# A change to a kernel

A Trainium2 kernel in Tile for eight cores. Each change is traced through the code before it is run; then its result is given, and at the end why.

## The inputs

From the reference program:

~~~python
kernel_name = 'mk_sandwich_d1_jaxref_r8_1efdc5'
~~~

The reference program's inputs, by name, type and shape, before any split over the cores:

~~~text
L0_attn_in_sequence_bwc: bfloat16 [2, 2048, 128]
L0_attn_projection_1nck: bfloat16 [1, 16, 128, 8]
L0_attn_halves: bfloat16 [16, 28]
L0_attn_diagonals_nk: bfloat16 [16, 8]
L0_attn_mixer_w: bfloat16 [128, 128]
L0_attn_mixer_b: bfloat16 [128]
L0_ffn_gate_w: bfloat16 [8, 128]
L0_ffn_beta: bfloat16 [8]
L0_ffn_gate_proj_w: bfloat16 [8, 128, 256]
L0_ffn_up_proj_w: bfloat16 [8, 128, 256]
L0_ffn_down_proj_w: bfloat16 [8, 256, 128]
L0_ffn_shared_gate_w: bfloat16 [1, 128, 256]
L0_ffn_shared_up_w: bfloat16 [1, 128, 256]
L0_ffn_shared_down_w: bfloat16 [1, 256, 128]
~~~

## The kernel

This version passes the check below.

~~~python
from contextlib import ExitStack
import ml_dtypes
import numpy as np
import concourse.bass as bass
from concourse import mybir
from concourse.libnrt import PhysicalAddress, get_dma_mask_from_physical
from concourse.replica_groups import logical_to_physical_core_id
A = mybir.AluOpType
F = mybir.ActivationFunctionType
X = mybir.AxisListType.X
bf = mybir.dt.bfloat16
f32 = mybir.dt.float32
E = mybir.EngineType
EPS = 1e-5
KSEL = 3
CHUNKS = ((0,), (1,), (2,), (3,))
NC = len(CHUNKS)
TIE = 1e-6
def input_shard_spec():
    return {"L0_attn_in_sequence_bwc": ("core_a", ("core_b", "hbm"), None)}
def _consts():
    mask = np.kron(np.eye(16), np.ones((8, 8))).astype(np.float32)
    sym = np.zeros((8, 8, 36), np.float32)
    iu, ju = np.triu_indices(8, 1)
    for n, (i, j) in enumerate(zip(iu, ju)):
        sym[i, j, n] = 1
        sym[j, i, n] = 1
    for d in range(8):
        sym[d, d, 28 + d] = 1
    sym = np.tile(sym.reshape(8, 288), (16, 1))
    tie = np.tile(-TIE / 2 * np.arange(8, dtype=np.float32), (128, 1))
    s3 = np.zeros((128, 2), np.float32)
    s3[:, 1] = 1
    s3[1] = (1, -1)
    return np.concatenate([mask, sym, tie, s3], 1).astype(ml_dtypes.bfloat16)
def kernel(tc, ins, outs):
    nc = tc.nc
    x = ins["L0_attn_in_sequence_bwc"]
    out = outs[0]
    c1_d = nc.inline_tensor(_consts(), name="c1")
    V, S, P, T = nc.vector, nc.scalar, nc.gpsimd, nc.tensor
    mm = T.matmul
    with ExitStack() as es:
        sb = es.enter_context(tc.sbuf_pool(name="sb", bufs=1))
        wk = es.enter_context(tc.sbuf_pool(name="wk", bufs=2))
        fw = {
            n: es.enter_context(tc.sbuf_pool(name="f" + n, bufs=b)) for n, b in (("sg", 19), ("hh", 6), ("xet", 8))
        }
        psg = es.enter_context(tc.psum_pool(name="psg", bufs=2))
        psu = es.enter_context(tc.psum_pool(name="psu", bufs=2))
        psm = es.enter_context(tc.psum_pool(name="psm", bufs=2))
        psa = es.enter_context(tc.psum_pool(name="psa", bufs=1))
        es.enter_context(tc.manual_schedule(engines={E.PE, E.DVE, E.Activation, E.SP, E.Pool}))
        def pst(tag, shape, dt=f32):
            pool = {"pg": psg, "pu": psu, "pm": psm, "aa": psa, "ab": psa}[tag]
            return pool.tile(shape, dt, name=tag)
        def sbt(shape, dt, name):
            return sb.tile(shape, dt, name=name)
        def bc(ap, n):
            return ap.rearrange("p (t o) -> p t o", o=1).to_broadcast([128, ap.shape[1], n])
        xs = sbt([128, 4, 128], bf, "xs")
        nc.sync.dma_start(out=xs[:, 0:2], in_=x[0, 0:256].rearrange("(p t) c -> p t c", t=2))
        q = sbt([128, 16, 8], bf, "q")
        nc.sync.dma_start(out=q[:], in_=ins["L0_attn_projection_1nck"][0].rearrange("n c k -> c n k"))
        for i in range(2):
            nc.sync.dma_start(
                out=xs[64 * i : 64 * i + 64, 2:4],
                in_=x[0, 256:512].rearrange("(j a i) c -> i a j c", j=2, i=2)[i],
            )
        c1t = sbt([128, 426], bf, "c1t")
        nc.sync.dma_start(out=c1t[:], in_=c1_d[:, :])
        msk, sym, tie, s3 = c1t[:, 0:128], c1t[:, 128:416], c1t[:, 416:424], c1t[0:3, 424:426]
        hd = sbt([128, 36], bf, "hd")
        hv = ins["L0_attn_halves"][:, :].rearrange("n (o i) -> n o i", o=1).to_broadcast([16, 8, 28])
        dv = ins["L0_attn_diagonals_nk"][:, :].rearrange("n (o i) -> n o i", o=1).to_broadcast([16, 8, 8])
        nc.sync.dma_start(out=hd[:, 0:28], in_=hv)
        nc.sync.dma_start(out=hd[:, 28:36], in_=dv)
        gwt = sbt([128, 8], bf, "gwt")
        nc.sync.dma_start(out=gwt[:], in_=ins["L0_ffn_gate_w"][:, :].rearrange("e c -> c e"))
        wm = sbt([128, 128], bf, "wm")
        nc.sync.dma_start(out=wm[:], in_=ins["L0_attn_mixer_w"][:, :])
        bcol = sbt([128, 1], bf, "bcol")
        nc.sync.dma_start(out=bcol[:], in_=ins["L0_attn_mixer_b"][:].rearrange("(c o) -> c o", o=1))
        betat = sbt([128, 8], bf, "betat")
        nc.sync.dma_start(out=betat[:], in_=ins["L0_ffn_beta"][:].partition_broadcast(128))
        wg = sbt([128, 9, 256], bf, "wg")
        wu = sbt([128, 9, 256], bf, "wu")
        wd = sbt([128, 9, 2, 128], bf, "wd")
        nc.sync.dma_start(out=wg[:, 8], in_=ins["L0_ffn_shared_gate_w"][0])
        nc.sync.dma_start(out=wu[:, 8], in_=ins["L0_ffn_shared_up_w"][0])
        nc.sync.dma_start(out=wd[:, 8], in_=ins["L0_ffn_shared_down_w"][0].rearrange("(p j) h -> p j h", j=2))
        def load_experts(w, name, h):
            e = slice(h * 4, h * 4 + 4)
            pat = "e (p j) h -> p e j h" if w is wd else "e h m -> h e m"
            kw = {"j": 2} if w is wd else {}
            return nc.sync.dma_start(out=w[:, e], in_=ins[f"L0_ffn_{name}_proj_w"][e].rearrange(pat, **kw))
        warm = sbt([128, 128], bf, "warm")
        V.memset(warm[:], 0.5)
        idf = sbt([128, 128], f32, "idf")
        V.memset(idf[:], 0.0)
        P.affine_select(
            out=idf[:], in_=idf[:], compare_op=A.not_equal, fill=1.0, base=0,
            pattern=[[-1, 128]], channel_multiplier=1,
        )
        dum = sbt([128, 2], f32, "dum")
        V.memset(dum[:], 1.0)
        epst = sbt([128, 1], f32, "epst")
        V.memset(epst[:], EPS)
        nhalf = sbt([128, 2], f32, "nhalf")
        V.memset(nhalf[:], -0.5)
        S.activation(dum[:, 0:1], dum[:, 1:2], F.Sqrt)
        pid = nc.vector.partition_id()
        base = (pid // 4) * 4
        idt = sbt([128, 128], bf, "idt")
        V.tensor_copy(idt[:], idf[:])
        idb = idt[:]
        jg = sbt([128, 144], bf, "jg")
        V.tensor_scalar(jg[:, 0:128], idf[:], -1.0 / 128, None, A.add)
        jc = jg[:, 0:128]
        def keep_warm(tile, n):
            for _ in range(n):
                mm(tile, warm[:], warm[:], start=True, stop=True)
        dt0 = pst("ab", [128, 128])
        keep_warm(dt0[:], 18)
        sall = sbt([128, 8, 8], f32, "sall")
        och = [sbt([128, len(ts), 128], bf, f"och{c}") for c, ts in enumerate(CHUNKS)]
        every = [sbt([(128, 64)[c // 2], 8, 1 + c // 2, 128], bf, f"ev{c}") for c in range(NC)]
        cc = es.enter_context(
            tc.collective(
                replica_groups=[list(range(8))], shared_outs=[sall[:]] + [ev[:] for ev in every], sems=1 + NC
            )
        )
        xt = sbt([128, 4, 128], bf, "xt")
        st = sbt([128, 4, 6], f32, "st")
        mv = sbt([128, 4, 2], f32, "mv")
        for h in range(2):
            px = pst("pm", [128, 2, 128], bf)
            for i in range(2):
                T.transpose(px[:, i], xs[:, 2 * h + i], idb)
            if h == 0:
                S.copy(xt[:, 0:2], px[:])
                keep_warm(dt0[:], 5)
                qf = q[:].rearrange("c n k -> c (n k)")
                pq = pst("pu", [128, 128])
                mm(pq[:], jc, qf, start=True, stop=True)
                qhl = sbt([128, 2, 128], bf, "qhl")
                S.copy(qhl[:, 0], pq[:])
                pqt = pst("pu", [128, 128])
                mm(pqt[:], qf, jc, start=True, stop=True)
        S.copy(xt[:, 2:4], px[:])
        m1, v1 = mv[:, :, 0], mv[:, :, 1]
        v1e = sbt([128, 4], f32, "v1e")
        rr1 = sbt([128, 4], f32, "rr1")
        for h in range(2):
            ts = slice(2 * h, 2 * h + 2)
            V.bn_stats(st[:, 2 * h], xs[:, 2 * h])
            if h:
                V.tensor_tensor(qhl[:, 1], pq[:], qhl[:, 0], A.subtract)
            V.bn_stats(st[:, 2 * h + 1], xs[:, 2 * h + 1])
            for t in (2 * h, 2 * h + 1):
                V.bn_aggr(mv[:, t], st[:, t])
            V.tensor_scalar(v1e[:, ts], v1[:, ts], EPS, None, A.add)
            V.reciprocal(rr1[:, ts], v1e[:, ts])
        r1 = sbt([128, 4], f32, "r1")
        sd1 = sbt([128, 4], f32, "sd1")
        for ts in (slice(0, 2), slice(2, 4)):
            S.activation(r1[:, ts], rr1[:, ts], F.Sqrt)
        mp = sbt([128, 8, 36], bf, "mp")
        P.tensor_tensor(
            mp[:],
            sym.rearrange("p (j i) -> p j i", j=8),
            hd[:].rearrange("p (o i) -> p o i", o=1).to_broadcast([128, 8, 36]),
            A.mult,
        )
        pz = [pst("pg", [128, 2, 128]), pst("pg", [128, 1, 128]), pst("aa", [128, 1, 128])]
        zs = sbt([128, 4, 128], bf, "zs")
        for p, ts in zip((pz[:1], pz[1:]), ((0, 1), (2, 3))):
            for k in range(2):
                for t in ts:
                    mm(
                        p[(t - ts[0]) % len(p)][:, t if t < 2 else 0], xt[:, t], qhl[:, k],
                        start=(k == 0 and t != 1), stop=(k == 1 and t != 0),
                    )
        V.tensor_tensor(zs[:, 0:2], pz[0][:], bc(r1[:, 0:2], 128), A.mult)
        S.activation(zs[:, 2], pz[1][:, 0], F.Copy, scale=r1[:, 2:3])
        V.tensor_scalar(zs[:, 3], pz[2][:, 0], r1[:, 3:4], None, A.mult)
        S.activation(sd1[:], v1e[:], F.Sqrt)
        qct = sbt([128, 128], f32, "qct")
        S.copy(qct[:], pqt[:])
        sd3 = sbt([128, 4, 3], bf, "sd3")
        P.tensor_copy(sd3[:, :, 0], sd1[:])
        P.tensor_copy(sd3[:, :, 1], sd3[:, :, 0])
        P.tensor_tensor(sd3[:, :, 2], sd1[:], sd3[:, :, 0], A.subtract)
        keep_warm(dt0[:], 6)
        pt = pst("pm", [128, 128])
        for t in range(4):
            mm(pt[:], zs[:, t], zs[:, t], start=(t == 0), stop=(t == 3))
        keep_warm(dt0[:], 8)
        m8 = sbt([128, 8], f32, "m8")
        V.tensor_reduce(m8[:], mp[:], X, A.add)
        tm = sbt([128, 128], f32, "tm")
        V.tensor_tensor(tm[:], pt[:], msk, A.mult)
        sc = sbt([128, 8], f32, "sc")
        V.tensor_reduce(sc[:], tm[:].rearrange("p (n l) -> p l n", n=16), X, A.add)
        mbd = sbt([128, 16, 8], f32, "mbd")
        P.tensor_tensor(
            mbd[:],
            msk.rearrange("p (n l) -> p n l", n=16),
            m8[:].rearrange("p (o l) -> p o l", o=1).to_broadcast([128, 16, 8]),
            A.mult,
        )
        inc = cc.remote_dma_broadcast_einops(
            sall[:], sc[:], remote_sem=cc.sems[0], repeat="R p f -> S p R f"
        )
        cc.wait_inc(cc.sems[0], inc, acquire=[sall[:]])
        pgc = pst("pu", [128, 8])
        mm(pgc[:], jc, gwt[:], start=True, stop=True)
        S.activation(jg[:, 128:136], pgc[:], F.Copy, scale=0.5)
        V.scalar_tensor_tensor(jg[:, 136:144], pgc[:], 0.5, jg[:, 128:136], A.mult, A.subtract)
        keep_warm(dt0[:], 4)
        e1 = sbt([128, 4], f32, "e1")
        P.tensor_scalar(e1[:], v1e[:], EPS, None, A.mult)
        bt = sbt([128, 8], f32, "bt")
        V.scalar_tensor_tensor(bt[:], betat[:], 0.5, tie, A.mult, A.add)
        pqm = pst("pu", [128, 128])
        mm(pqm[:], mbd[:].rearrange("p n l -> p (n l)"), qct[:], start=True, stop=True)
        keep_warm(dt0[:], 5)
        qmt = sbt([128, 128], f32, "qmt")
        S.copy(qmt[:], pqm[:])
        pw = pst("pu", [128, 136])
        mm(pw[:], wm[:], jg[:, 0:136], start=True, stop=False)
        mm(pw[:, 128:136], wm[:], jg[:, 136:144], start=False, stop=True)
        wma = sbt([128, 136], f32, "wma")
        S.copy(wma[:], pw[:])
        pb = pst("pu", [3, 136])
        s3f = sbt([3, 2], f32, "s3f")
        P.tensor_copy(s3f[:], s3)
        bh = sbt([3, 136], bf, "bh")
        b3c = bcol[:].to_broadcast([128, 3])
        mm(pb[:], b3c, jg[:, 0:136], start=True, stop=False)
        mm(pb[:, 128:136], b3c, jg[:, 136:144], start=False, stop=True)
        keep_warm(dt0[:], 3)
        S.copy(bh[:], pb[:])
        ssum = sbt([128, 8], f32, "ssum")
        ssum_i = V.tensor_reduce(ssum[:], sall[:, bass.ds(base, 4), :].rearrange("p r l -> p l r"), X, A.add)
        for h in range(2):
            for w, name in ((wg, "gate"), (wu, "up"), (wd, "down")):
                tc.add_manual_dep(
                    load_experts(w, name, h).ins,
                    ssum_i.ins.name,
                    mybir.DependencyInfo(mybir.DependencyClass.Sync, mybir.DependencyReason.DATA),
                    reason="exchange first",
                )
        sbd = sbt([128, 16, 8], f32, "sbd")
        V.tensor_tensor(
            sbd[:],
            msk.rearrange("p (n l) -> p n l", n=16),
            ssum[:].rearrange("p (o l) -> p o l", o=1).to_broadcast([128, 16, 8]),
            A.mult,
        )
        bs = sbt([3, 136], f32, "bs")
        V.tensor_scalar(bs[:], bh[:], s3f[:, 1:2], None, A.mult)
        b3 = sbt([3, 136], bf, "b3")
        V.scalar_tensor_tensor(b3[:], pb[:], s3f[:, 0:1], bs[:], A.mult, A.add)
        pv = pst("pm", [128, 136])
        mm(pv[:], sbd[:].rearrange("p n l -> p (n l)"), wma[:], start=True, stop=True)
        vv = sbt([128, 136], f32, "vv")
        S.copy(vv[:], pv[:])
        psd = pst("aa", [3, 4, 128], bf)
        for t in range(4):
            T.transpose(psd[:, t], sd3[:, t], idb)
        keep_warm(dt0[:], 3)
        sdt = sbt([3, 4, 128], bf, "sdt")
        S.copy(sdt[:], psd[:])
        pw2 = pst("pm", [128, 136])
        mm(pw2[:], qmt[:], vv[:], start=True, stop=True)
        keep_warm(dt0[:], 3)
        pu_ = [pst(t, [128, 128]) for t in ("pg", "pu", "aa", "ab")]
        for t in range(4):
            mm(pu_[t][:], sdt[:, t], b3[:, 0:128], start=True, stop=False)
        pxg = pst("pg", [128, 4, 8])
        for t in range(4):
            for k in range(2):
                mm(
                    pxg[:, t], xt[:, t], jg[:, 128 + 8 * k : 136 + 8 * k],
                    start=(t == 0 and k == 0), stop=(t == 3 and k == 1),
                )
        w2 = sbt([128, 2, 136], bf, "w2")
        S.copy(w2[:, 0], pw2[:])
        xg = sbt([128, 4, 8], f32, "xg")
        S.copy(xg[:], pxg[:])
        V.tensor_tensor(w2[:, 1], pw2[:], w2[:, 0], A.subtract)
        pug = pst("pm", [128, 4, 8])
        for k in range(2):
            for t in range(4):
                mm(pu_[t][:], xt[:, t], w2[:, k, 0:128], start=False, stop=(k == 1))
        for t in range(4):
            for k in range(2):
                mm(pug[:, t], xt[:, t], w2[:, k, 128:136], start=(t == 0 and k == 0), stop=False)
        for t in range(4):
            mm(pug[:, t], sdt[:, t], b3[:, 128:136], start=False, stop=(t == 3))
        dt1 = pst("pu", [128, 128])
        keep_warm(dt1[:], 38)
        ss = sbt([128, 4], f32, "ss")
        c2 = sbt([128, 4], f32, "c2")
        def square(t):
            ja = wk.tile([128, 128], f32, name="ja")
            S.activation(ja[:], pu_[t][:], F.Square, accum_out=ss[:, t : t + 1])
        def cov(t):
            jb = wk.tile([128, 128], f32, name="jb")
            V.scalar_tensor_tensor(
                jb[:], pu_[t][:], 1.0 / 64, xs[:, t], A.mult, A.mult, accum_out=c2[:, t : t + 1]
            )
        for f, ts in ((square, (0, 1)), (cov, (2, 3)), (square, (2, 3)), (cov, (0, 1))):
            for t in ts:
                f(t)
        t4 = {n: sbt([128, 4], f32, n) for n in ("a4", "ra", "g1", "g2", "p4", "v3", "rv", "r2", "r3")}
        r4s = {n: sbt([128, 4, 8], f32, n) for n in ("lg", "lh", "lr", "lb", "mx", "sel", "th")}
        r2, r3 = t4["r2"], t4["r3"]
        y1 = sbt([128, 4, 128], f32, "y1")
        x2 = sbt([128, 4, 128], bf, "x2")
        def make_y1(t):
            V.scalar_tensor_tensor(y1[:, t], pu_[t][:], r2[:, t : t + 1], xs[:, t], A.mult, A.add)
        V.scalar_tensor_tensor(t4["a4"][:], ss[:], 1.0 / 128, e1[:], A.mult, A.add)
        V.reciprocal(t4["ra"][:], t4["a4"][:])
        S.activation(r2[:], t4["ra"][:], F.Sqrt)
        V.scalar_tensor_tensor(t4["g1"][:], ss[:], 1.0 / 128, t4["ra"][:], A.mult, A.mult)
        V.tensor_tensor(t4["g2"][:], t4["g1"][:], v1e[:], A.add)
        V.tensor_tensor(t4["p4"][:], c2[:], r2[:], A.mult)
        V.tensor_tensor(r4s["lh"][:], pug[:], bc(r2[:], 8), A.mult)
        V.tensor_tensor(t4["v3"][:], t4["p4"][:], t4["g2"][:], A.add)
        V.tensor_tensor(r4s["lg"][:], r4s["lh"][:], xg[:], A.add)
        V.reciprocal(t4["rv"][:], t4["v3"][:])
        S.activation(r3[:], t4["rv"][:], F.Sqrt)
        S.activation(dum[:, 0:1], dum[:, 1:2], F.Silu)
        def make_x2(eng, t):
            eng.tensor_scalar(x2[:, t], y1[:, t], m1[:, t : t + 1], r3[:, t : t + 1], A.subtract, A.mult)
        xb = [None] * NC
        def make_xb(c):
            ts = CHUNKS[c]
            pxt = pst("pm", [128, len(ts), 128], bf)
            for i, t in enumerate(ts):
                T.transpose(pxt[:, i], x2[:, t], idb)
            if c == 0:
                keep_warm(dt1[:], 9)
            xb[c] = sbt([128, len(ts), 128], bf, f"xb{c}")
            (V.tensor_copy if c < 2 else S.copy)(xb[c][:], pxt[:])
        cw = sbt([128, 4, 8], bf, "cw")
        make_y1(0)
        make_x2(V, 0)
        V.tensor_tensor(r4s["lr"][:], r4s["lg"][:], bc(r3[:], 8), A.mult)
        S.activation(r4s["th"][:], r4s["lr"][:], F.Tanh)
        make_y1(1)
        make_x2(P, 1)
        V.tensor_tensor(
            r4s["lb"][:], r4s["lr"][:], bt[:].rearrange("p (o e) -> p o e", o=1).to_broadcast([128, 4, 8]), A.add
        )
        make_xb(0)
        for t in range(4):
            V.max(r4s["mx"][:, t], r4s["lb"][:, t])
        V.tensor_tensor(r4s["sel"][:], r4s["lb"][:], r4s["mx"][:, :, 1:2].to_broadcast([128, 4, 8]), A.is_ge)
        V.scalar_tensor_tensor(cw[:], r4s["th"][:], 1.0, r4s["sel"][:], A.add, A.mult)
        split = (((8,), (0, 1), (2, 3), (4, 5), (6, 7)), ((8, 0), (1, 2), (3, 4), (5, 6), (7,)))
        steps = [(c, es_) for c in range(NC) for es_ in split[c // 2]]
        NS = len(steps)
        first = {c: min(n for n in range(NS) if steps[n][0] == c) for c in range(NC)}
        last = {c: max(n for n in range(NS) if steps[n][0] == c) for c in range(NC)}
        sgs, pus, xes, hhs = {}, {}, {}, {}
        acc = [None] * NC
        ct = sbt([8, 4, 128], bf, "ct")
        cbc = sbt([128, 8, 4, 128], bf, "cbc")
        def new(n, tile):
            c, es_ = steps[n]
            w = len(es_) * 2 * len(CHUNKS[c]) * 128
            return tile[:, 0:w].rearrange("p (k j t q) -> p k j t q", k=len(es_), j=2, t=len(CHUNKS[c]))
        def project(n, tag, w, rhs):
            pt_ = new(n, pst(tag, [128, 512]))
            for k, e in enumerate(steps[n][1]):
                for j in range(2):
                    mm(pt_[:, k, j], w[:, e, j::2], rhs[k], start=True, stop=True)
            return pt_
        def gate(n):
            c, es_ = steps[n]
            pg = project(n, "pg", wg, [xb[c][:]] * len(es_))
            sgs[n] = new(n, fw["sg"].tile([128, 512], bf, name="sg"))
            S.activation(sgs[n], pg, F.Silu)
        def up(n):
            pus[n] = project(n, "pm" if n > 8 and n % 3 == 0 else "pu", wu, xes[n])
        def hidden(n):
            hhs[n] = new(n, fw["hh"].tile([128, 512], bf, name="hh"))
            V.tensor_tensor(hhs[n], sgs[n], pus[n], A.mult)
        def by_pe(n):
            return 0 < n <= KSEL
        def scaled(n):
            c, es_ = steps[n]
            t0, nt = CHUNKS[c][0], len(CHUNKS[c])
            xes[n] = [xb[c][:]] * len(es_)
            routed = [e for e in es_ if e != 8]
            if not routed:
                return
            e0, ne = routed[0], len(routed)
            xet = fw["xet"].tile([128, ne, nt, 128], bf, name="xet")
            xin = xb[c][:].rearrange("p (o t) q -> p o t q", o=1).to_broadcast([128, ne, nt, 128])
            if by_pe(n) or n == first[1] + 1:
                ps = pst("pm", [128, ne, nt, 128])
                for k, e in enumerate(routed):
                    mm(
                        ps[:, k], idt[0:8, e : e + 1].to_broadcast([8, 128]), ct[:, t0 : t0 + nt],
                        start=True, stop=True,
                    )
            if by_pe(n):
                V.tensor_tensor(xet[:], ps[:], xin, A.mult)
            else:
                if n == first[1] + 1:
                    S.copy(cbc[:, e0 : e0 + ne, t0 : t0 + nt], ps[:])
                P.tensor_tensor(xet[:], xin, cbc[:, e0 : e0 + ne, t0 : t0 + nt], A.mult)
            for k, e in enumerate(es_):
                if e != 8:
                    xes[n][k] = xet[:, e - e0]
        def spread(e, ts):
            nc.sync.dma_start(
                out=cbc[:, e, ts],
                in_=ct[e : e + 1, ts].rearrange("o (z t) q -> o z t q", z=1).to_broadcast(
                    [1, 128, ts.stop - ts.start, 128]
                ),
            )
        def down(n):
            c, es_ = steps[n]
            if n == first[c]:
                acc[c] = pst(("aa", "ab")[c % 2], [128, len(CHUNKS[c]), 128])
            for i in range(len(CHUNKS[c])):
                for k, e in enumerate(es_):
                    for j in range(2):
                        mm(
                            acc[c][:, i],
                            hhs[n][:, k, j, i],
                            wd[:, e, j],
                            start=(n == first[c] and i == 0 and k == 0 and j == 0),
                            stop=(n == last[c] and i == len(CHUNKS[c]) - 1 and k == len(es_) - 1 and j == 1),
                        )
        s4 = sbt([128, 4, 6], f32, "s4")
        v4 = sbt([128, 4, 2], f32, "v4")
        fc = sbt([128, 4, 128], f32, "fc")
        r4 = sbt([128, 4], f32, "r4")
        nm = sbt([128, 4], f32, "nm")
        ve = sbt([128, 4], f32, "ve")
        def norm(c, part):
            t = CHUNKS[c][0]
            col = slice(t, t + 1)
            if part == 0:
                V.bn_stats(s4[:, t], acc[c][:, 0])
            elif part == 1:
                V.bn_aggr(v4[:, t], s4[:, t])
            elif part == 2:
                V.tensor_scalar(ve[:, col], v4[:, t, 1:2], EPS, None, A.add)
                P.tensor_tensor(r4[:, col], ve[:, col], nhalf[:, 0:1], A.pow)
            elif part == 3:
                V.scalar_tensor_tensor(nm[:, col], v4[:, t, 0:1], -1.0, r4[:, col], A.mult, A.mult)
                S.activation(fc[:, t], acc[c][:, 0], F.Identity, bias=nm[:, col], scale=r4[:, col])
            if part == 4:
                V.tensor_tensor(och[c][:, 0], fc[:, t], y1[:, t], A.add)
        out8 = out[:, :, :].rearrange("b (r n) h -> (b r) n h", r=4)
        def store(c):
            if c < 2:
                o = out8[:, 0:256].rearrange("r (p t) h -> p r t h", t=2)[:, :, c : c + 1]
            else:
                o = out8[:, 128 * c : 128 * c + 128].rearrange("r (a i) h -> a r i h", i=2)
            nc.sync.dma_start(out=o, in_=every[c][:])
        def send(c):
            sem = cc.sems[1 + c]
            for arm in tc.SwitchCoreId([E.Pool, E.SP], n=128):
                r = arm.logical % 8
                phys = [
                    logical_to_physical_core_id(arm.logical - r + k, arm.node_id_4, trn_type="TRN2") for k in range(8)
                ]
                masks = [get_dma_mask_from_physical(p, phys[0]) for p in phys]
                home = PhysicalAddress.from_phys(phys[0], node_id=arm.node_id_4)
                if c < 2:
                    pairs = [
                        (every[c][:, r].rearrange("p t h -> p (t h)"), och[c][:].rearrange("p t h -> p (t h)"))
                    ]
                else:
                    pairs = [(every[c][:, r, i], och[c][64 * i : 64 * i + 64, 0]) for i in range(2)]
                for dst, src in pairs:
                    cc.remote_dma(
                        dst, src, remote_sem=sem, pid=home.pnc, routing_id=home.rid, dma_engine_mask=masks[r]
                    )
                if r == 0:
                    total = sum(bin(m).count("1") for m in masks) * len(pairs)
                    cc.wait_inc(sem, total, acquire=[every[c][:]])
                    store(c)
        def lead(n):
            return 5 if n < 6 else 4 if n < 10 else 3
        scaled(0)
        gate(0)
        up(0)
        gate(1)
        pc = pst("pm", [8, 4, 128], bf)
        for t in range(4):
            T.transpose(pc[:, t], cw[:, t], idb)
        make_y1(2)
        make_x2(P, 2)
        make_y1(3)
        gate(2)
        V.tensor_scalar(ct[:, 0], pc[:, 0], 0.5, None, A.mult)
        hidden(0)
        V.tensor_scalar(ct[:, 1:4], pc[:, 1:4], 0.5, None, A.mult)
        scaled(1)
        gate(3)
        gate(4)
        for e in (6, 7):
            spread(e, slice(0, 1))
        for e in (2, 3, 4, 5, 6, 7, 0, 1):
            spread(e, slice(1 if e > 1 else 2, 4))
        make_xb(1)
        gates, xets = 4, 1
        for n in range(NS):
            if n == 4:
                make_xb(2)
            if n == 9:
                make_xb(3)
            if n == 1:
                make_x2(P, 3)
            for k in range(xets + 1, min(n + (2 if n < 2 else 4), NS - 1) + 1):
                if n >= 2 or by_pe(k):
                    scaled(k)
                    xets = k
            for c in range(2):
                if n == last[c] + 2:
                    norm(c, 0)
                if n == last[c] + 3:
                    norm(c, 2)
                if n == last[c] + 4:
                    norm(c, 3)
                if n == last[c] + 5:
                    norm(c, 4)
                    send(c)
            if n == last[2] + 2:
                for part in range(3):
                    norm(2, part)
            if n == last[2] + 3:
                norm(2, 3)
                S.activation(dum[:, 0:1], dum[:, 1:2], F.Sqrt)
            if n + 1 < NS:
                up(n + 1)
                hidden(n + 1)
            for c in range(2):
                if n == last[c] + 2:
                    norm(c, 1)
            if n == last[2] + 4:
                norm(2, 4)
                send(2)
            if n >= 1:
                down(n - 1)
            while gates < min(n + lead(n), NS - 1):
                gates += 1
                gate(gates)
        down(NS - 1)
        c = NC - 1
        norm(c, 0)
        norm(c, 1)
        S.activation(r4[:, 3:4], v4[:, 3, 1:2], F.Sqrt, bias=epst[:])
        V.tensor_scalar(fc[:, 3], acc[c][:, 0], v4[:, 3, 0:1], None, A.subtract)
        V.reciprocal(r4[:, 3:4], r4[:, 3:4])
        V.scalar_tensor_tensor(och[c][:, 0], fc[:, 3], r4[:, 3:4], y1[:, 3], A.mult, A.add)
        send(c)
~~~

## The check

Each version is built for the chip and then run in the instruction-level simulator with its race detector on. The run must end, and the outputs must be finite and agree with the reference within bounds. A version can fail by a data race, a semaphore race, a deadlock, NaN or inf, wrong values, a read of memory that it has not written, or a refusal by the build. The simulator fills memory that was never written with NaN and refuses most reads of bytes that still belong to an earlier tile. Tile gives a tile its slot at its first write; tiles of one tag take their slots in the order in which the code first writes them, while other ready work may be reordered; a deadlock over slots is found when the kernel is built.

## Change 1, to the kernel above

~~~diff
--- before.py
+++ after.py
@@ -122,6 +122,8 @@
                 mm(tile, warm[:], warm[:], start=True, stop=True)
         dt0 = pst("ab", [128, 128])
         keep_warm(dt0[:], 18)
+        cw = sbt([128, 4, 128], bf, "cw")
+        P.memset(cw[:], 0.0)
         sall = sbt([128, 8, 8], f32, "sall")
         och = [sbt([128, len(ts), 128], bf, f"och{c}") for c, ts in enumerate(CHUNKS)]
         every = [sbt([(128, 64)[c // 2], 8, 1 + c // 2, 128], bf, f"ev{c}") for c in range(NC)]
@@ -217,7 +219,11 @@
         mm(pgc[:], jc, gwt[:], start=True, stop=True)
         S.activation(jg[:, 128:136], pgc[:], F.Copy, scale=0.5)
         V.scalar_tensor_tensor(jg[:, 136:144], pgc[:], 0.5, jg[:, 128:136], A.mult, A.subtract)
-        keep_warm(dt0[:], 4)
+        psd = pst("aa", [3, 4, 128], bf)
+        for t in range(4):
+            T.transpose(psd[:, t], sd3[:, t], idb)
+        sdt = sbt([3, 4, 128], bf, "sdt")
+        S.copy(sdt[:], psd[:])
         e1 = sbt([128, 4], f32, "e1")
         P.tensor_scalar(e1[:], v1e[:], EPS, None, A.mult)
         bt = sbt([128, 8], f32, "bt")
@@ -266,41 +272,35 @@
         mm(pv[:], sbd[:].rearrange("p n l -> p (n l)"), wma[:], start=True, stop=True)
         vv = sbt([128, 136], f32, "vv")
         S.copy(vv[:], pv[:])
-        psd = pst("aa", [3, 4, 128], bf)
-        for t in range(4):
-            T.transpose(psd[:, t], sd3[:, t], idb)
-        keep_warm(dt0[:], 3)
-        sdt = sbt([3, 4, 128], bf, "sdt")
-        S.copy(sdt[:], psd[:])
+        keep_warm(dt0[:], 8)
         pw2 = pst("pm", [128, 136])
         mm(pw2[:], qmt[:], vv[:], start=True, stop=True)
-        keep_warm(dt0[:], 3)
         pu_ = [pst(t, [128, 128]) for t in ("pg", "pu", "aa", "ab")]
         for t in range(4):
             mm(pu_[t][:], sdt[:, t], b3[:, 0:128], start=True, stop=False)
-        pxg = pst("pg", [128, 4, 8])
+        dt2 = pst("pg", [128, 128])
+        keep_warm(dt2[:], 3)
+        w2 = sbt([128, 2, 136], bf, "w2")
+        S.copy(w2[:, 0], pw2[:])
+        V.tensor_tensor(w2[:, 1], pw2[:], w2[:, 0], A.subtract)
+        pug = pst("pm", [128, 4, 8])
+        for k in range(2):
+            for t in range(4):
+                mm(pu_[t][:], xt[:, t], w2[:, k, 0:128], start=False, stop=(k == 1))
+        for t in range(4):
+            for k in range(2):
+                mm(pug[:, t], xt[:, t], w2[:, k, 128:136], start=(t == 0 and k == 0), stop=False)
+        for t in range(4):
+            mm(pug[:, t], sdt[:, t], b3[:, 128:136], start=False, stop=(t == 3))
+        pxg = pst("pm", [128, 4, 8])
         for t in range(4):
             for k in range(2):
                 mm(
                     pxg[:, t], xt[:, t], jg[:, 128 + 8 * k : 136 + 8 * k],
                     start=(t == 0 and k == 0), stop=(t == 3 and k == 1),
                 )
-        w2 = sbt([128, 2, 136], bf, "w2")
-        S.copy(w2[:, 0], pw2[:])
-        xg = sbt([128, 4, 8], f32, "xg")
-        S.copy(xg[:], pxg[:])
-        V.tensor_tensor(w2[:, 1], pw2[:], w2[:, 0], A.subtract)
-        pug = pst("pm", [128, 4, 8])
-        for k in range(2):
-            for t in range(4):
-                mm(pu_[t][:], xt[:, t], w2[:, k, 0:128], start=False, stop=(k == 1))
-        for t in range(4):
-            for k in range(2):
-                mm(pug[:, t], xt[:, t], w2[:, k, 128:136], start=(t == 0 and k == 0), stop=False)
-        for t in range(4):
-            mm(pug[:, t], sdt[:, t], b3[:, 128:136], start=False, stop=(t == 3))
         dt1 = pst("pu", [128, 128])
-        keep_warm(dt1[:], 38)
+        keep_warm(dt1[:], 34)
         ss = sbt([128, 4], f32, "ss")
         c2 = sbt([128, 4], f32, "c2")
         def square(t):
@@ -314,6 +314,8 @@
         for f, ts in ((square, (0, 1)), (cov, (2, 3)), (square, (2, 3)), (cov, (0, 1))):
             for t in ts:
                 f(t)
+        xg = sbt([128, 4, 8], f32, "xg")
+        S.copy(xg[:], pxg[:])
         t4 = {n: sbt([128, 4], f32, n) for n in ("a4", "ra", "g1", "g2", "p4", "v3", "rv", "r2", "r3")}
         r4s = {n: sbt([128, 4, 8], f32, n) for n in ("lg", "lh", "lr", "lb", "mx", "sel", "th")}
         r2, r3 = t4["r2"], t4["r3"]
@@ -342,10 +344,9 @@
             for i, t in enumerate(ts):
                 T.transpose(pxt[:, i], x2[:, t], idb)
             if c == 0:
-                keep_warm(dt1[:], 9)
+                keep_warm(dt1[:], 7)
             xb[c] = sbt([128, len(ts), 128], bf, f"xb{c}")
             (V.tensor_copy if c < 2 else S.copy)(xb[c][:], pxt[:])
-        cw = sbt([128, 4, 8], bf, "cw")
         make_y1(0)
         make_x2(V, 0)
         V.tensor_tensor(r4s["lr"][:], r4s["lg"][:], bc(r3[:], 8), A.mult)
@@ -359,7 +360,7 @@
         for t in range(4):
             V.max(r4s["mx"][:, t], r4s["lb"][:, t])
         V.tensor_tensor(r4s["sel"][:], r4s["lb"][:], r4s["mx"][:, :, 1:2].to_broadcast([128, 4, 8]), A.is_ge)
-        V.scalar_tensor_tensor(cw[:], r4s["th"][:], 1.0, r4s["sel"][:], A.add, A.mult)
+        V.scalar_tensor_tensor(cw[:, :, 0:8], r4s["th"][:], 1.0, r4s["sel"][:], A.add, A.mult)
         split = (((8,), (0, 1), (2, 3), (4, 5), (6, 7)), ((8, 0), (1, 2), (3, 4), (5, 6), (7,)))
         steps = [(c, es_) for c in range(NC) for es_ in split[c // 2]]
         NS = len(steps)
@@ -367,7 +368,7 @@
         last = {c: max(n for n in range(NS) if steps[n][0] == c) for c in range(NC)}
         sgs, pus, xes, hhs = {}, {}, {}, {}
         acc = [None] * NC
-        ct = sbt([8, 4, 128], bf, "ct")
+        ct = sbt([128, 4, 128], bf, "ct")
         cbc = sbt([128, 8, 4, 128], bf, "cbc")
         def new(n, tile):
             c, es_ = steps[n]
@@ -405,7 +406,7 @@
                 ps = pst("pm", [128, ne, nt, 128])
                 for k, e in enumerate(routed):
                     mm(
-                        ps[:, k], idt[0:8, e : e + 1].to_broadcast([8, 128]), ct[:, t0 : t0 + nt],
+                        ps[:, k], idt[:, e : e + 1].to_broadcast([128, 128]), ct[:, t0 : t0 + nt],
                         start=True, stop=True,
                     )
             if by_pe(n):
@@ -495,7 +496,7 @@
         gate(0)
         up(0)
         gate(1)
-        pc = pst("pm", [8, 4, 128], bf)
+        pc = pst("pm", [128, 4, 128], bf)
         for t in range(4):
             T.transpose(pc[:, t], cw[:, t], idb)
         make_y1(2)
@@ -538,15 +539,14 @@
             if n == last[2] + 2:
                 for part in range(3):
                     norm(2, part)
-            if n == last[2] + 3:
-                norm(2, 3)
-                S.activation(dum[:, 0:1], dum[:, 1:2], F.Sqrt)
             if n + 1 < NS:
                 up(n + 1)
                 hidden(n + 1)
             for c in range(2):
                 if n == last[c] + 2:
                     norm(c, 1)
+            if n == last[2] + 3:
+                norm(2, 3)
             if n == last[2] + 4:
                 norm(2, 4)
                 send(2)
@@ -555,6 +555,8 @@
             while gates < min(n + lead(n), NS - 1):
                 gates += 1
                 gate(gates)
+                if gates == NS - 1:
+                    S.activation(dum[:, 0:1], dum[:, 1:2], F.Sqrt)
         down(NS - 1)
         c = NC - 1
         norm(c, 0)
~~~

### Trace

1. The hunks in order.
- Hunk 1: `cw` becomes `[128, 4, 128]` bf and is zeroed by `P.memset` early.
- Hunk 2: `psd` (tag "aa"), its four transposes and the `sdt` copy move up to just after `pgc`; `keep_warm(dt0[:], 4)` goes.
- Hunk 3: warm counts on `dt0` change; new `dt2` on tag "pg"; `w2` and `pug` come earlier; `pxg` moves from "pg" to "pm" and behind `pug`; `dt1` warms 34 times.
- Hunk 4: the `xg` copy moves behind the square/cov loop.
- Hunk 5: `dt1` warms 7 times in `make_xb(0)`; the old `cw` line goes.
- Hunk 6: the `cw` write targets `[:, :, 0:8]`.
- Hunks 7 to 9: `ct` and `pc` get 128 partitions; the selecting matmul contracts over 128 rows.
- Hunks 10 and 11: `norm(2, 3)` moves behind `hidden(n + 1)`; the dummy Sqrt moves behind the last gate.

2. Are all bytes of `cw` written before the transposes? `P.memset(cw[:], 0.0)` covers all 4×128 columns, and `V.scalar_tensor_tensor(cw[:, :, 0:8], r4s["th"][:], 1.0, ...)` overwrites 8 of each 128, shape [128,4,8] on both sides. The Pool-to-Vector overwrite is on one tile, so Tile orders it. `T.transpose(pc[:, t], cw[:, t], idb)` reads afterwards. The name is allocated once, since the old allocation is removed. No NaN bytes remain.

3. Shape of `pc`: input [128,128] gives output [128,128] bf per t, 4×256 = 1024 bytes, inside one 2 KiB bank. The Trainium skill warns that a 2-byte transpose writes pairs; each run is 128 elements, even and 4-byte aligned, so every element lands at its own address. Rows 8 to 127 are zeros.

4. Is the widened broadcast matmul correct? `idt[:, e : e + 1].to_broadcast([128, 128])` against `ct[:, t0 : t0 + nt]`: out[m,q] = sum over p of idt[p,e]·ct[p,q] = ct[e,q]. Both operands start at partition 0 and span 128. Rows 8 to 127 of `ct` must be finite: `V.tensor_scalar(ct[:, 0], pc[:, 0], 0.5, ...)` and the `1:4` form now write all 128 partitions, with zeros there. For scaled(1), c=0, only `ct[:, 0:1]` is read; for n=6, c=1, `ct[:, 1:2]`, after the second write. `spread` still reads row e under 8. The value is unchanged.

5. The "aa" slot: order is `pz[2]`, `psd`, `pu_[2]`, `acc[0]`, the same as before. `psd` needs `pz[2]` released, which is `V.tensor_scalar(zs[:, 3], pz[2][:, 0], ...)`, far above on Vector. It needs `sd3`, whose three Pool writes precede `mbd` on Pool and depend on `sd1` from Scalar, issued earlier than the new `S.copy(sdt[:], psd[:])`. Does Scalar block itself? The copy waits on PE transposes, which wait on Pool and on `pgc`, whose inputs are `jc` and `gwt`. Neither waits on anything later on Scalar. `sdt` is then ready for `pu_`, under the same name. No cycle here.

6. The "ab" slot: `dt0`, `pu_[3]`, `acc[1]`, `acc[3]`. The last `dt0` write is now `keep_warm(dt0[:], 8)`, before the first write of `pu_[3]`. A later `dt0` access would touch a released bank; the later warms are on `dt2` and `dt1` only. Clean.

7. The "pg" slots: `pz[0]`, `pz[1]`, `pu_[0]`, `dt2`, gate 0, gate 1. `pu_[0]` and `dt2` each take a slot that a `zs` read has freed. Could `dt2` starting with `start=True` clear bits of the open group in `pu_[0]`? They are two live tiles of a two-slot pool in PSUM padded to a bank, so different banks; `first_mm` clears only its own bank, as the Trainium skill states. `dt2` has no reader, so its slot frees after three matmuls. Gate 0 takes it, and gate 1 waits for `make_y1(0)` on `pu_[0]`, which Vector issues with no need of gate 1.

8. The "pm" slots: px0 a, px1 b, pt a, pv b, pw2 a, pug b, pxg a, pxt0 a, pc b. `pug` waits for `S.copy(vv...)`. `pxg` waits for `V.tensor_tensor(w2[:, 1], pw2[:], w2[:, 0], A.subtract)`; `pug`'s k=1 matmuls earlier on PE already need that, so nothing new blocks. pxt0 needs b freed by the `lh` read of `pug`, or a freed by the `xg` copy. Does either depend on pxt0? `lh` needs `r2`, which needs `ss` and the `r2` Sqrt on Scalar; Scalar order is square 0..3, xg copy, r2 Sqrt. The xg copy needs the pxg matmuls, on PE before `dt1` and pxt0. No cycle. pc then follows, and scaled(1)'s `ps` has a slot from pxt0.

9. Accumulation flags. `pu_[t]` opens with `start=True`, waits through `dt2`, and ends at k=1 in `w2`; its bank sees nothing else. `pxg` starts only at t=0, k=0; the other columns have clear bits, so k=0 overwrites and k=1 adds. Between those, only `dt1` follows, in "pu". `pug`'s last start=False matmuls with `sdt` add as before.

10. Tag "pu" keeps its order: pq, pqt, pgc, pqm, pw, pb, `pu_[1]`, `dt1`, up 0. `dt1` is used last in `make_xb(0)` before up(0). Counts 34 and 7 change no data.

11. Is `xg` written before its read? The copy stands before `V.tensor_tensor(r4s["lg"][:], r4s["lh"][:], xg[:], A.add)`. It is. Scalar reads `pxg` while PE writes `dt1`, in different tags and banks.

12. The tail. NS = 20, last = 4, 9, 14, 19. At n=14 gates reaches 17, n=15 gives 18, n=16 gives 19. So the dummy Sqrt is issued once, at n=16 behind gate 19, the last Silu. At n=17 `norm(2, 3)` now follows up(18) and hidden(18). Can hidden(18) wait on `norm(2, 3)`? It needs sgs[18] (Scalar, n=15) and up(18) in "pm", neither fed by the norm. `nm` needs `r4` from Pool at n=16, part 2. The Identity bias and scale are then ready, and `norm(2, 4)` with `send(2)` comes at n=18, later. `acc[2]` in "aa" has no successor, so the delay holds nobody. The Trainium skill says the back end places a table load before each activation that needs one, so moving the dummy alters time only. `dum[:, 1:2]` is still the memset 1.0.

13. Space: `cw` grows by 960 bytes per partition; `ct` already reserved its 1024 on every partition. The large tiles sum to well under 208 KiB, so no refusal. `P.memset` targets SBUF, legal for Pool.

14. Weighing. No fault was found. The riskiest new access is the 128-row contraction over `ct`, whose rows 8 to 127 would be unwritten but for `P.memset(cw[:], 0.0)` and the 128-partition `pc` and `ct`, which close it. Next is `pxg` on "pm", closed by the `w2[:, 1]` subtract. The forecast is a pass.

Verdict before the run: it passes the check (chance of passing: 94 in 100).

### Result

The version passed the check.

## Why change 1 passed

A near version deadlocked:

~~~text
concourse.bass_interp.DeadlockException: Deadlock detected!
Tile ab_365 (needed by I-369, InstMatmult from kernel.py::280) is waiting for a slot of tag 'ab' (without tag= or offset=, a tile's tag is its name) of pool 'psa' (bufs=1); all of that tag's slots are held by ab_168.
If the tiles on a line above must be live at the same time, raise bufs= for their tag or give some of them another tag.
Core 0, ins I-370, InstMatmult from kernel.py::122 deadlocked waiting for instruction I-369, InstMatmult from kernel.py::280 to start in instruction I-370
[cut]
~~~

From that version to this one:

~~~diff
--- before.py
+++ after.py
@@ -279,5 +279,6 @@
         for t in range(4):
             mm(pu_[t][:], sdt[:, t], b3[:, 0:128], start=True, stop=False)
-        keep_warm(dt0[:], 3)
+        dt2 = pst("pg", [128, 128])
+        keep_warm(dt2[:], 3)
         w2 = sbt([128, 2, 136], bf, "w2")
         S.copy(w2[:, 0], pw2[:])
~~~

The weak place is the tag "ab", whose pool `psa` has `bufs=1`. `dt0` holds that single slot from the start, and `pu_[3]` takes it next with its `start=True` matmul. A tile is released only after all its accessors, and PE matmuls start in program order, as the Trainium skill states. So, with `tc.manual_schedule` keeping PE's instructions in the order written, every matmul on `dt0` must precede the first one on `pu_[3]`.

Here that holds. `keep_warm(dt0[:], 8)` stands before the `pu_` loop. The warming behind that loop writes `dt2 = pst("pg", [128, 128])`, in the two-slot pool `psg`. `pu_[0]` holds one of those slots and the reads of `pz[0]` and `pz[1]` have freed both.

The near version had `keep_warm(dt0[:], 3)` behind the loop. Its message names the pair: `ab_365`, needed by I-369 from the `pu_` loop, waits for the slot held by `ab_168`, which is `dt0`. I-370, from the `mm` in `keep_warm`, is stuck behind I-369. The slot could be freed only after I-370, and I-370 could not start before I-369. The rule comes from the message and from Tile's release of tiles. In the earlier passing kernel, all `dt0` warming also stood before the `pu_` loop.

On a chip. No chip run of this version is shown, and a pass in the simulator leaves that open.

The trace in hindsight. The forecast was right. Step 6 decided it: `keep_warm(dt0[:], 8)` is the last write to `dt0` and precedes the first write of `pu_[3]`; step 7 found the slot for `dt2`.

Step 6 is false in "A later `dt0` access would touch a released bank": the message shows the slot still held by `ab_168`, so `pu_[3]` cannot start and the queue locks.

Step 5 gives the "aa" order as `pz[2]`, `psd`, `pu_[2]`, `acc[0]`; `acc[2]` comes after these, as step 12 uses it.

Step 13 sums no total and calls it "well under 208 KiB"; the pass settles that the space suffices. The pass of the check, build and simulator, also settles the doubts over `cw`, the "pm" order and the late `norm(2, 3)`.

To carry over. When warming matmuls are moved past the first write of another tile of a one-slot tag, check that no access to the old tile remains behind that write on the same in-order engine. Where `tc.manual_schedule` fixes that engine's order, as here for PE, such an access keeps the slot held, and the build finds a deadlock.
